# A change to a kernel

A Trainium2 kernel in Tile. Each change is traced through the code before it is run; then its result is given, and at the end why.

## The inputs

From the reference program:

~~~python
kernel_name = 'mk_seq_postln_d1_jaxref_r4_43dfb8'
~~~

The reference program's inputs, by name, type and shape:

~~~text
L0_attn_x: float32 [8, 1024, 256]
L0_attn_Wq: float32 [256, 1024]
L0_attn_bq: float32 [1024]
L0_attn_Wk: float32 [256, 1024]
L0_attn_bk: float32 [1024]
L0_attn_Wv: float32 [256, 1024]
L0_attn_bv: float32 [1024]
L0_attn_Wo: float32 [1024, 256]
L0_attn_bo: float32 [256]
L0_ffn_in_proj_w: float32 [768, 256]
L0_ffn_in_proj_b: float32 [768]
L0_ffn_out_proj_w: float32 [256, 256]
L0_ffn_out_proj_b: float32 [256]
L0_ffn_ln1_g: float32 [256]
L0_ffn_ln1_b: float32 [256]
L0_ffn_ln2_g: float32 [256]
L0_ffn_ln2_b: float32 [256]
L0_ffn_wg: float32 [256, 8]
L0_ffn_w1: float32 [8, 256, 1024]
L0_ffn_b1: float32 [8, 1024]
L0_ffn_w2: float32 [8, 1024, 256]
L0_ffn_b2: float32 [8, 256]
~~~

## The kernel

This version passes the check below. Parts that the changes do not touch are left out, as marked.

~~~python
from contextlib import ExitStack
import concourse.bass as bass
import concourse.tile as tile
from concourse import mybir
from concourse.masks import make_identity, make_upper_triangular
from concourse._compat import with_exitstack
FP = mybir.dt.float32
BF = mybir.dt.bfloat16
I32 = mybir.dt.int32
ET = mybir.EngineType
AF = mybir.ActivationFunctionType
ALU = mybir.AluOpType
AX = mybir.AxisListType
PSUM = bass.MemoryType.PSUM
P = 128
D = 256
DC = D // P
H1, C1 = 16, 64
HID = H1 * C1
L, N = 8, 1024
NT = L * N // P
NJ = N // P
E, FF = 8, 1024
FC = FF // P
CAP = L * N // E
PB = P // L
HW2 = 64
RW = 2 * D + 1
EARLY = 2
EPS = 1e-5
MASKED = 1e30
@with_exitstack
def fused_kernel(ctx: ExitStack, tc: tile.TileContext, a: dict, out: bass.AP):
    nc = tc.nc
    const = ctx.enter_context(tc.tile_pool(name="const", bufs=1))
    small = ctx.enter_context(tc.tile_pool(name="small", bufs=4))
    ident = const.tile([P, P], FP, name="ident")
    make_identity(nc, ident)
    mhalf = const.tile([P, 1], FP, name="mhalf")
    nc.gpsimd.memset(mhalf, -0.5)
    dram = ctx.enter_context(tc.tile_pool(name="dram", bufs=1, space=bass.MemoryType.DRAM))
    x1_d = dram.tile([L * N, D], FP, name="x1_d")
    lg_d = dram.tile([NJ, P, L, E], FP, name="lg_d")
    rows_d = dram.tile([L * N, RW], FP, name="rows_d")
    def norm_scalars(r, rs=None):
        st = small.tile([P, 6], FP, name="st")
        nc.vector.bn_stats(out=st, in_=r)
        mv = small.tile([P, 2], FP, name="mv")
        nc.vector.bn_aggr(out=mv, in_=st)
        ve = small.tile([P, 1], FP, name="ve")
        nc.gpsimd.tensor_scalar(ve, mv[:, 1:2], EPS, None, ALU.add)
        if rs is None:
            rs = small.tile([P, 1], FP, name="rs")
        nc.gpsimd.tensor_tensor(rs, ve, mhalf, ALU.pow)
        return mv[:, 0:1], rs
    both = ctx.enter_context(tc.tile_pool(name="both", bufs=1))
    share = {
        "wk": both.tile([P, DC, HID], FP, name="wk"),
        "wq": both.tile([P, DC, HID], FP, name="wq"),
        "wv": both.tile([P, DC, HID], FP, name="wv"),
        "bias": both.tile([P, 2, HID + 4 * E], FP, name="bias"),
        "V": both.tile([P, 2, H1, 4, 32], FP, name="V0"),
        "R": both.tile([P, 4, 8, C1], FP, name="R0"),
        "bqk": both.tile([P, 4], FP, name="bqk"),
        "in_b_v": both.tile([P, D + E], FP, name="row_in_b_v"),
        "wg": both.tile([P, DC, E], FP, name="wg"),
        "ww": both.tile([P, DC, 3, E], FP, name="ww"),
        "wrow": both.tile([P, 2, E], FP, name="wrow"),
        "mean": both.tile([P, E], FP, name="mean"),
        **{n: both.tile([P, DC], FP, name=f"col_{n}") for n in ("ln1_g", "ln1_b", "out_b")},
        "rep": both.tile([P, L, PB], BF, name="rep"),
        "other": both.tile([P, L, PB], BF, name="other"),
# ... lines 73 to 83 left out
    def matrix(t, axes):
        return t.rearrange(f"p {axes} -> p ({axes})")[:, : FC * D * (2 if axes == "j h u c" else 1)].rearrange("p (f d) -> p f d", d=D)
    V = matrix(share["V"], "j h u c")
# ... lines 87 to 92 left out
    late = ctx.enter_context(tc.tile_pool(name="late", bufs=1))
    keep = {
        "w12": late.tile([P, DC, E, D], FP, name="w12"),
        "acc": late.tile([P, E, D], FP, name="acc"),
        "hot": late.tile([P, E, NT], FP, name="hot"),
        "gain": late.tile([P, D], FP, name="gain"),
        "red": late.tile([P, NT], FP, name="red"),
# ... lines 100 to 104 left out
def constants(nc, late, keep):
    def new(name, shape):
        keep[name] = late.tile(shape, FP, name=name)
        return keep[name]
    def count(name, shape, pattern, base, step):
        nc.gpsimd.iota(
            new(name, shape), pattern=pattern, base=base, channel_multiplier=step, allow_small_or_imprecise_dtypes=True
        )
# ... lines 113 to 124 left out
def phase_a(tc, a, ident, x1_d, norm_scalars, share, view):
    nc = tc.nc
    G = 4
    NR = 4
# ... lines 129 to 153 left out
    with (
        tc.tile_pool(name="aw", bufs=1) as wp,
        tc.tile_pool(name="ax", bufs=2) as xp,
        tc.tile_pool(name="aone", bufs=1) as op,
        tc.tile_pool(name="atok", bufs=2) as tp,
        tc.tile_pool(name="apair", bufs=3, space=PSUM) as pq,
        tc.tile_pool(name="aps", bufs=1, space=PSUM) as pps,
        tc.manual_schedule(),
    ):
# ... lines 163 to 165 left out
        def load(t):
            xT = xp.tile([P, DC, P], FP, name="xT")
            nc.sync.dma_start(xT, xT_d[:, :, t * P : (t + 1) * P])
            xT_of[t] = xT
# ... lines 170 to 179 left out
        bv = wp.tile([P, HID // P], FP, name="bv")
        bv_c = a["bv"].rearrange("(c p) -> p c", p=P)
        for to, of, n in ((0, 0, 2), (2, 5, 3), (5, 2, 3)):
            nc.scalar.dma_start(bv[:, to : to + n], bv_c[:, of : of + n], allow_slow_non_contiguous=True)
        wo = wp.tile([P, HID // P, D], FP, name="wo")
        nc.sync.dma_start(wo, a["Wo"].rearrange("(c p) d -> p c d", p=P))
        bo = wp.tile([P, D], FP, name="bo")
        nc.scalar.dma_start(bo, a["bo"].partition_broadcast(P))
        spare = [[wp.tile([P, 2, 512], FP, name=f"e{i}{j}") for j in range(2)] for i in range(3)]
        sel = wp.tile([P, 4, 32], BF, name="sel")
        late = wp.tile([P, 32], BF, name="late")
# ... lines 191 to 199 left out
        HH = HID // 2
        lim = {}
        for n, big in (("hi", 3e38), ("lo", -3e38)):
            lim[n] = wp.tile([P, HH], BF, name=f"lim_{n}")
            nc.vector.memset(lim[n], big)
            nc.vector.memset(lim[n].rearrange("p (h c) -> p h c", c=C1)[:, :, 0:1], -big)
        odd = wp.tile([P, 1], FP, name="odd")
        nc.vector.tensor_reduce(odd, ident.rearrange("p (t s b) -> p s t b", s=2, b=4)[:, 1], AX.XY, ALU.add)
        minus = wp.tile([P, 4], FP, name="minus")
# ... lines 209 to 212 left out
        NV = 2 * H1 - TC // C1
        Rs, Ls, Vs = [], [], []
        for i in range(2):
            Ls.append(wp.tile([P, 16, 4, 32], FP, name=f"L{i}"))
            R = wp.tile([P, 4, 8, C1], FP, name=f"R{i}") if i else share["R"]
            nc.gpsimd.memset(R, 0.0)
            Rs.append(R)
            V = wp.tile([P, NV, 4, 32], FP, name=f"V{i}") if i else share["V"].rearrange("p j h u c -> p (j h) u c")[:, :NV]
# ... lines 221 to 224 left out
        def preset(i):
            nc.vector.tensor_copy(Ls[i], minus[:, None, :, None].to_broadcast([P, 16, 4, 32]))
        preset(0)
        event = wp.tile([1, 1], FP, name="event")
        wait = mybir.DependencyInfo(mybir.DependencyClass.Sync, mybir.DependencyReason.DATA)
        nd = wp.tile([P, 2, HID], FP, name="nd")
        Ss = [wp.tile([P, 4, 2 * G, C1], FP, name=f"S{i}") for i in range(2)]
        nc.gpsimd.memset(Ss[0][:, :, 2 * G - 2 :, 0:32], 0.0)
        nc.gpsimd.memset(Ss[1][:, :, :3, 0:32], 0.0)
        part = {w: wp.tile([P, 2, TC // 2], FP, name=f"part{w}") for w in (16, 8, 4, 2, 1)}
# ... lines 235 to 237 left out
        def shared(one):
            state["last"] = one
        def behind(one):
            tc.add_manual_dep(one.ins, state["last"].ins.name, wait, reason="shared port")
        def proj_k(t, half):
            if half == 0:
                state["k", t] = xp.tile([P, HID], FP, name="k")
            k = state["k", t]
            cols = slice(half * 512, half * 512 + 512)
            ps = pps.tile([P, 512], FP, name="ps")
            for c in range(DC):
                nc.tensor.matmul(ps, xT_of[t][:, c, :], w["k"][:, c, cols], start=c == 0, stop=c == DC - 1)
            nc.vector.tensor_tensor(k[:, cols], ps, bias["k"][:, cols], ALU.add)
        def proj_v(t, half):
            if half == 0:
                state["vT", t] = op.tile([P, HID // P, P], FP, name="vT")
            vT = state["vT", t]
            ps = pps.tile([P, 512], FP, name="ps")
# ... lines 256 to 271 left out
        def spread_v(t, ww, half):
            src = state["vT", t].rearrange("p i (w u a b) -> p i w u a b", w=2, u=4, a=4)
            for qd in (2 * half, 2 * half + 1):
                r, at, n = qd // 2, H1 * (qd % 2), 8 - qd % 2 * (2 + qd // 2)
                V = Vs[ww][:, at + r : at + r + 2 * n - 1 : 2].rearrange("p i u (a b) -> p i u a b", a=4)
                for aa in range(4):
                    shared(
                        nc.vector.tensor_copy(
                            V[32 * aa : 32 * aa + 32, :, :, aa, 0:4],
                            src[32 * qd : 32 * qd + 32, :n, ww, :, aa, :],
                        )
                    )
        def proj_q(t, half):
            qm = state["qm", t]
            cols = slice(half * 512, half * 512 + 512)
            ps = pps.tile([P, 512], FP, name="ps")
            for c in range(DC):
                nc.tensor.matmul(ps, xT_of[t][:, c, :], w["q"][:, c, cols], start=c == 0, stop=c == DC - 1)
            nc.vector.scalar_tensor_tensor(
                qm[:, 0, cols], ps, C1**-0.5, bias["q"][:, cols], ALU.mult, ALU.add
            )
        def extrema(t, half):
            if half == 0:
                state["qm", t] = xp.tile([P, 2, HID], FP, name="qm")
            k = state["k", t]
            cols = slice(half * HH, half * HH + HH)
            hi = state["qm", t][:, 1, cols]
            nc.vector.tensor_tensor_scan(hi, lim["hi"], k[:, cols], 0.0, ALU.min, ALU.max)
            lo = op.tile([P, HH], FP, name="lo")
            shared(nc.vector.tensor_tensor_scan(lo, lim["lo"], k[:, cols], 0.0, ALU.max, ALU.min))
            state["lo", t, half] = lo
        def products(t, half):
            qm = state["qm", t]
            cols = slice(half * HH, half * HH + HH)
            hi, lo = qm[:, 1, cols], state["lo", t, half]
            behind(nc.gpsimd.tensor_tensor(hi, hi, qm[:, 0, cols], ALU.mult))
            nc.gpsimd.tensor_tensor(lo, lo, qm[:, 0, cols], ALU.mult)
        def maxima(t, half):
            hi, lo = state["qm", t][:, 1, half * HH : half * HH + HH], state["lo", t, half]
            shared(nc.vector.tensor_tensor(hi, hi, lo, ALU.max))
        def build(t, r):
            ww, g = divmod(r, 2)
            cols = slice(g * 512, g * 512 + 512)
            tok = slice(64 * ww, 64 * ww + 64)
            R = Rs[r % 2].rearrange("(y b) c h i -> y b c (h i)", b=4)
            q = state["qm", t][tok].rearrange("(x b) s f -> x b s f", b=4)
            moved = []
            for b in range(4):
                moved.append((None, nc.gpsimd.dma_start(R[:, b, b, :], q[:, b, :, cols])))
            Lt = Ls[r % 2].rearrange("(u a s b) g c j -> u a s b g c j", u=4, a=4, s=2)
            k = state["k", t][tok].rearrange("(u a b) (g j) -> u a b g j", u=4, a=4, j=32)
            for u in range(4):
                for aa in range(4):
                    queue = nc.scalar if t + r == 0 and aa % 2 else nc.gpsimd if u == 3 and aa > 1 else nc.sync
                    one = queue.dma_start(
                        Lt[u, aa, 0, :, :, aa, :], k[u, aa, :, 16 * g : 16 * g + 16, :]
                    )
                    moved.append((u, one))
            state["moved"] = moved
        def gather(r):
            one = nc.gpsimd.memset(event, 0.0)
            for _, dma in state["moved"]:
                tc.add_manual_dep(one.ins, dma.ins.name, wait, reason="operands")
            state["ready", r % 2] = one, state["moved"]
        def scores(t, c, which):
            r = c // 2
            R, Lt = Rs[r % 2], Ls[r % 2]
            h0 = (c % 2) * G
            pair = [pq.tile([P, 2, 512], FP, name="pair") for _ in range(2)]
            bank = [pair[u // 2][:, u % 2, :] for u in range(4)]
            work = plan[c % 4][which]
            n = max(w[2] for w in work)
            starts, at = {}, 0
            for h, jb, m, mask in work:
                starts[h] = at
                at += 4 * m
            fill = [starts[w[0]] for w in work if w[3]]
            masked = [w[0] for w in work if w[3]]
            a0, a1 = fill[0], fill[-1] + 4 * n
            for h, jb, m, mask in sorted(work, key=lambda w: w[3]):
                if h == masked[0]:
                    for u in range(4):
                        pr = slice(32 * u, 32 * u + 32)
                        nc.tensor.matmul(
                            bank[u][:, a0:a1].rearrange("p (n i) -> p n i", i=n)[:, :, 0:32],
                            sel[pr].rearrange("p a j -> p (a j)"),
                            late[pr, None, :].to_broadcast([32, (a1 - a0) // n, 32]),
                            start=True,
                            stop=False,
                            skip_group_check=True,
                        )
                for u in range(4):
                    pr = slice(32 * u, 32 * u + 32)
                    one = nc.tensor.matmul(
                        bank[u][:, starts[h] : starts[h] + 4 * m].rearrange("p (b i) -> p b i", i=m),
                        Lt[pr, 2 * (h0 + h) + jb].rearrange("p a j -> p (a j)"),
                        R[pr, :, h0 + h, 64 - m :],
                        start=not mask,
                        stop=not mask or h == masked[-1],
                        skip_group_check=True,
                    )
                    ready, moved = state["ready", r % 2]
                    tc.add_manual_dep(one.ins, ready.ins.name, wait, reason="operands")
                    for part_, dma in moved:
                        if part_ is None or part_ == u:
                            tc.declare_no_dep(one.ins, dma.ins, reason="waited for by the event")
            es = spare.pop(0)
            for i in range(2):
                nc.scalar.activation(es[i][:, :, :at], pair[i][:, :, :at], AF.Exp)
            state["e", t, c, which] = es, starts
        def sums(t, c, which):
            ww, g = divmod(c, 4)
            h0 = g * G
            ps = pps.tile([P, 512], FP, name="sum")
            alone = which == "inner"
            heads = inner[g] if alone else (2 * which, 2 * which + 1)
            groups = (2,) if alone else (which, 2)
            spans, at = [], 0
            for h in heads:
                hp = h0 + h
                v = 2 * slot[hp // 2] + hp % 2
                todo = [(k, w) for k in groups for w in plan[g][k] if w[0] == h]
                width = max(w[2] for _, w in todo)
                dst = ps[:, at : at + 4 * width].rearrange("p (b i) -> p b i", b=4)
                spans.append((at, width))
                at += 4 * width
                for x, (k, (_, jb, n, _)) in enumerate(todo):
                    e, starts = state["e", t, c, k]
                    for u in range(4):
                        nc.tensor.matmul(
                            dst[32 * u : 32 * u + 32, :, width - n :],
                            Vs[ww][:, H1 * jb + v, u, :],
                            e[u // 2][:, u % 2, starts[h] : starts[h] + 4 * n].rearrange("p (b i) -> p b i", b=4),
                            start=x == 0,
                            stop=x == len(todo) - 1,
                            skip_group_check=True,
                        )
            last = alone or which == 1 and g not in inner
            if not alone:
                spare.append(state.pop(("e", t, c, which))[0])
            if last:
                spare.append(state.pop(("e", t, c, 2))[0])
            also = alone and c == 6 and t + 1 < NT
            if also:
                token_v_more(t + 1, ps, 2 * P)
            S = Ss[g // 2]
            to = G * (g % 2) + heads[0]
            pieces = [(0, 2)] if spans[0][1] == spans[1][1] else [(0, 1), (1, 1)]
            for x, nh in pieces:
                start, width = spans[x]
                nc.scalar.copy(
                    S[:, :, to + x : to + x + nh, C1 - width :].rearrange("p b h i -> p h b i"),
                    ps[:, start : start + 4 * nh * width].rearrange("p (h b i) -> p h b i", h=nh, b=4),
                )
            if also:
                token_v_more_out(t + 1, ps, 2 * P)
            if last and g % 2 == 1:
                state["back"] = ww, g
                if c != 1:
                    bring_back(t)
        def bring_back(t):
            ww, g = state["back"]
            S, h0 = Ss[g // 2], g * G
            tok = nd[64 * ww : 64 * ww + 64].rearrange("(x b) s f -> x b s f", b=4)
            Sx = S.rearrange("(x b) c h i -> x b c (h i)", b=8)
            cols = slice((h0 - G) * C1, (h0 + G) * C1)
            for b in range(4):
                nc.gpsimd.dma_start(tok[:, b, 0, cols], Sx[:, b, b, :])
            nc.gpsimd.dma_start(nd[64 * ww : 64 * ww + 64, 1, cols], Sx[:, 4])
        def token_v(t, ps):
            for i in range(2):
                nc.tensor.transpose(ps[:, (2 + i) * P : (3 + i) * P], state["vT", t][:, HID // P - 2 + i, :], ident)
            state["vt", t] = op.tile([P, TC], FP, name="vt")
            state["pv", t] = ps
        def token_v_more(t, ps, at):
            for x, (ch, r) in enumerate(((2, slice(96, 128)), (5, slice(0, 32)))):
                nc.tensor.matmul(
                    ps[:, at + 32 * x : at + 32 * x + 32],
                    state["vT", t][:, slot[ch], :],
                    ident[:, r],
                    start=True,
                    stop=True,
                )
        def token_v_more_out(t, ps, at):
            for x in range(2):
                nc.scalar.copy(
                    state["vt", t][:, (TC - 32) * x : (TC - 32) * x + 32], ps[:, at + 32 * x : at + 32 * x + 32]
                )
        def token_v_out(t):
            nc.scalar.copy(state["vt", t][:, 32 : TC - 32], state["pv", t][:, 2 * P :])
        def token_row(row, level, second):
            w, b, nb = level
            if w:
                return row.rearrange("p (b z i) -> p b z i", z=2, i=w)[:, b : b + nb, second, :]
            return row
        def token_tiles(t, n):
            tiles = []
            flat, at = None, 0
            for w, b, nb in levels[n]:
                if w > 1:
                    if flat is None:
                        size = sum(x * x * y for x, _, y in levels[n] if x > 1)
                        flat = (tp if n != "F" else op).tile([P, size], FP, name="s" if n != "F" else "s4")
                    s = flat[:, at : at + nb * w * w].rearrange("p (b i j) -> p b i j", b=nb, i=w)
                    at += nb * w * w
                else:
                    s = part[w][:, 1, :]
                    s = s[:, :, None] if w else s
                tiles.append(s)
            state["s", t, n] = flat, tiles
        def token_scores(t, n):
            token_tiles(t, n)
            for level, s in zip(levels[n], state["s", t, n][1]):
                w = level[0]
                k, q = token_row(state["k", t][:, own], level, 0), token_row(state["qm", t][:, 0, own], level, 1)
                if w > 1:
                    shape = [P, level[2], w, w]
                    k, q = k[:, :, None, :].to_broadcast(shape), q[:, :, :, None].to_broadcast(shape)
                shared(nc.vector.tensor_tensor(s, k, q, ALU.mult))
        def token_less(t, n):
            for level, s in zip(levels[n], state["s", t, n][1]):
                w = level[0]
                m = token_row(state["qm", t][:, 1, own], level, 1)
                if w > 1:
                    m = m[:, :, :, None].to_broadcast([P, level[2], w, w])
                one = nc.gpsimd.tensor_tensor(s, s, m, ALU.subtract)
                if level is levels[n][0]:
                    behind(one)
        def token_exp(t, n):
            flat, tiles = state["s", t, n]
            if flat is not None:
                nc.scalar.activation(flat, flat, AF.Exp)
            for level, s in zip(levels[n], tiles):
                if level[0] < 2:
                    nc.scalar.activation(s, s, AF.Exp)
        def token_weigh(t, n):
            work = list(zip(levels[n], state["s", t, n][1]))
            for level, s in work:
                if level[0] > 1:
                    nc.vector.tensor_reduce(token_place(level, 1), s, AX.X, ALU.add)
            for level, s in work:
                w, b, nb = level
                v = token_row(state["vt", t], level, 0)
                if w > 1:
                    to, v = s, v[:, :, None, :].to_broadcast([P, nb, w, w])
                else:
                    num = part[w][:, 0, :]
                    to = num[:, :, None] if w else num
                shared(nc.vector.tensor_tensor(to, s, v, ALU.mult))
        def token_place(level, z):
            w, b, nb = level
            return part[w][:, z, :].rearrange("p (b i) -> p b i", i=w)[:, b : b + nb, :]
        def token_sums(t, n):
            for level, s in zip(levels[n], state["s", t, n][1]):
                if level[0] > 1:
                    nc.vector.tensor_reduce(token_place(level, 0), s, AX.X, ALU.add)
        columns = (slice(0, T0), own, slice(T0 + TC, HID))
        def complete(t):
            both = nd[:, :, own]
            nc.vector.tensor_tensor(both, both, corner, ALU.add)
            for w, p in part.items():
                if w == 0:
                    continue
                rows = both.rearrange("p s (b z i) -> p s b z i", z=2, i=w)[:, :, :, 1, :]
                shared(
                    nc.vector.tensor_tensor(rows, rows, p.rearrange("p s (b i) -> p s b i", i=w), ALU.add)
                )
        def invert(t, n):
            if n == 0:
                state["att", t] = op.tile([P, HID], FP, name="att")
            cols = columns[n]
            nc.vector.reciprocal(state["att", t][:, cols], nd[:, 1, cols])
        def divide(t, n):
            att, cols = state["att", t], columns[n]
            shared(nc.vector.tensor_tensor(att[:, cols], att[:, cols], nd[:, 0, cols], ALU.mult))
        def store(t):
            nc.sync.dma_start(x1_d[t * P : (t + 1) * P, :], state["x1o", t])
        def turn(t):
            state["attT", t] = op.tile([P, HID // P, P], FP, name="attT")
            ps = pq.tile([P, 2, 512], FP, name="pair").rearrange("p a (c t) -> p (a c) t", t=P)
            for c in range(HID // P):
                nc.tensor.transpose(ps[:, c, :], state["att", t][:, c * P : (c + 1) * P], ident)
            nc.scalar.copy(state["attT", t], ps)
        def residual(t):
            xr = op.tile([P, D], FP, name="xr")
            nc.sync.dma_start(xr, x_d[:, t, :])
            state["xr", t] = xr
        def residual_bias(t):
            xr = state["xr", t]
            nc.gpsimd.tensor_tensor(xr, xr, bo, ALU.add)
        def output_v(t):
            ps = pps.tile([P, 512], FP, name="ps")
            if t + 1 < NT:
                token_v(t + 1, ps)
            if 0 < t <= NT:
                state["po", t - 1] = ps
                output(t - 1, 0)
        def output_o(t):
            if t > 0:
                output(t - 1, 1)
            if t + 1 < NT:
                token_v_out(t + 1)
        def output(t, half):
            attT, ps = state["attT", t], state["po", t]
            for c in range(4 * half, 4 * half + 4):
                nc.tensor.matmul(
                    ps[:, :D], attT[:, c, :], wo[:, c, :], start=c == 0, stop=c == HID // P - 1
                )
            if half == 1:
                r = op.tile([P, D], FP, name="r")
                nc.vector.tensor_tensor(r, ps[:, :D], state["xr", t], ALU.add)
                state["r", t] = r, norm_scalars(r)
        def normal(t):
            r, (mean, rs) = state["r", t]
            o = op.tile([P, D], FP, name="x1o")
            nc.vector.tensor_scalar(o, r, mean, rs, ALU.subtract, ALU.mult)
            state["x1o", t] = o
# ... lines 589 to 599 left out
                nc.sync.dma_start(share["in_b_v"][:, :D], a["in_b_v"].partition_broadcast(P))
            else:
                nc.sync.dma_start(view["x"][n - 1], x1_v[n - 1])
        def lead_mask():
            rep, other = share["rep"], share["other"]
            nc.vector.memset(rep, 0.0)
            nc.vector.memset(other, 0.0)
            for h in range(2):
                r = slice(h * HW2, h * HW2 + PB)
                nc.vector.tensor_copy(rep[r], ident[r, None, r].to_broadcast([PB, L, PB]))
                nc.vector.tensor_scalar(other[r], rep[r], -1.0, MASKED, ALU.add, ALU.mult)
            bqk = share["bqk"]
            nc.vector.tensor_scalar(bqk[:, 0:2], bqk[:, 0:2], HW2**-0.5, None, ALU.mult)
        def lead_logits():
            def column(n):
                return share[n][:, :, None].to_broadcast([P, DC, E])
            ww, wg, mean, wrow = (share[n] for n in ("ww", "wg", "mean", "wrow"))
            ones = share["wk"][:, 0, HID - P :]
            nc.vector.memset(ones, 1.0)
            w = ww[:, :, 0, :]
            nc.vector.tensor_tensor(w, wg, column("ln1_g"), ALU.mult)
            ps = pq.tile([P, 2, 512], FP, name="pair")
            for c in range(DC):
                nc.tensor.matmul(ps[:, 0, :E], ones, w[:, c, :], start=c == 0, stop=c == DC - 1)
            nc.vector.tensor_scalar(mean, ps[:, 0, :E], 1.0 / D, None, ALU.mult)
            nc.vector.tensor_tensor(w, w, mean[:, None, :].to_broadcast([P, DC, E]), ALU.subtract)
            nc.vector.tensor_copy(view["wi"][:, :, 3 * D :], w)
            nc.vector.tensor_tensor(ww[:, :, 1, :], w, column("out_b"), ALU.mult)
            nc.vector.tensor_tensor(ww[:, :, 2, :], wg, column("ln1_b"), ALU.mult)
            for c in range(DC):
                nc.tensor.matmul(
                    ps[:, 1, : 2 * E],
                    ones,
                    ww[:, c, 1:, :].rearrange("p k e -> p (k e)"),
                    start=c == 0,
                    stop=c == DC - 1,
                )
            nc.vector.tensor_copy(wrow, ps[:, 1, : 2 * E].rearrange("p (k e) -> p k e", k=2))
            nc.vector.tensor_copy(share["in_b_v"][:, D:], wrow[:, 0, :])
        def lead_turn(k):
            ps = pq.tile([P, 2, 512], FP, name="pair")
            for i in range(4):
                for c in range(DC):
                    n = 2 * (i % 2) + c
                    nc.tensor.transpose(
                        ps[:, i // 2, n * P : (n + 1) * P], view["x"][0][:, 4 * k + i, c * P : (c + 1) * P], ident
                    )
            for i in range(4):
                (nc.scalar.copy if i % 2 else nc.vector.tensor_copy)(
                    view["xT"][:, :, :, 4 * k + i, :],
                    ps[:, i // 2, (i % 2) * D : (i % 2 + 1) * D].rearrange("p (c b n) -> p c b n", c=DC, n=PB),
                )
        def lead_qk(c, which):
            xT = view["xT"].rearrange("p c b l n -> p c (b l n)")
            ch = which * DC + c
            ps = pq.tile([P, 2, 512], FP, name="pair")
            for half in range(2):
                for d in range(DC):
                    nc.tensor.matmul(
                        ps[:, half, :],
                        view["wi"][:, d, ch * P : (ch + 1) * P],
                        xT[:, d, half * 512 : half * 512 + 512],
                        start=d == 0,
                        stop=d == DC - 1,
                    )
            nc.scalar.activation(
                view["qk"][:, c, which, :],
                ps.rearrange("p h n -> p (h n)"),
                AF.Identity,
                bias=share["bqk"][:, ch : ch + 1],
                scale=1.0 if which else HW2**-0.5,
            )
        def lead_v(k):
            xT = view["xT"].rearrange("p c b l n -> p c b (l n)")
            ps = pq.tile([P, 2, 512], FP, name="pair")
            for b in range(2):
                for d in range(DC):
                    nc.tensor.matmul(
                        ps[:, b, : D + E],
                        xT[:, d, 2 * k + b, :],
                        view["wi"][:, d, 2 * D :],
                        start=d == 0,
                        stop=d == DC - 1,
                    )
            nc.vector.tensor_tensor(
                view["v"][:, 2 * k : 2 * k + 2, :],
                ps[:, :, : D + E],
                share["in_b_v"][:, None, :].to_broadcast([P, 2, D + E]),
                ALU.add,
            )
        lead = {
            (NT - 1, 1): [(lead_load, 0)],
            (NT - 1, 3): [(lead_load, 1), (lead_mask,)],
            (NT - 1, 5): [(lead_logits,)],
            (NT - 1, 6): [(lead_load, 2)],
            (NT, 0): [(lead_turn, 0), (lead_turn, 1)],
            (NT, 1): [(lead_qk, 0, 0)],
            (NT, 2): [(lead_qk, 0, 1)],
            (NT, 8): [
                (lead_v, 0),
                (lead_v, 1),
                (lead_qk, 1, 0),
                (lead_qk, 1, 1),
                (lead_v, 2),
                (lead_v, 3),
            ],
        }
        between = {
            0: ("+", proj_k, 0), 1: ("+", proj_k, 1), 2: ("+", proj_q, 0), 3: ("+", proj_q, 1),
            4: ("+", proj_v, 0), 5: ("+", proj_v, 1), 6: ("all", output_v), 7: ("all", output_o),
        }
        fill_a = {
            0: [("", spread_v, 1, 0), ("", spread_v, 1, 1)],
            2: [("-", residual)],
            3: [("", bring_back)],
            5: [("-", residual_bias)],
            6: [("", token_sums, "B"), ("+", token_scores, "A")],
        }
        middle = {
            0: [("", token_exp, "A")],
            2: [("", token_exp, "F")],
            3: [("", token_exp, "B")],
            4: [("", token_exp, "D")],
            6: [("", token_exp, "C")],
        }
        fill_b = {
            0: [
                ("", token_less, "F"), ("", token_less, "B"),
                ("-", invert, 0), ("-", invert, 2), ("+", extrema, 0),
            ],
            1: [("-", complete), ("", token_weigh, "A"), ("", token_scores, "D")],
            2: [
                ("+", products, 0), ("", token_less, "D"),
                ("-", invert, 1), ("", token_sums, "A"), ("-", divide, 0), ("-", divide, 1), ("-", divide, 2),
            ],
            3: [("", token_scores, "C"), ("+", maxima, 0), ("+", extrema, 1), ("", token_weigh, "F")],
            4: [
                ("-", turn), ("+", products, 1), ("", token_less, "C"),
                ("", token_sums, "F"), ("", token_weigh, "B"),
            ],
            5: [
                ("+", spread_v, 0, 0), ("+", spread_v, 0, 1), ("+", maxima, 1), ("--", normal),
                ("", token_weigh, "D"),
            ],
            6: [("", token_weigh, "C"), ("+", token_less, "A"), ("", token_sums, "C"), ("+", token_scores, "F")],
            7: [("+", token_scores, "B")],
        }
        def side(t, job):
            if job is None:
                return
            which, fn, *args = job
            tt = t + {"+": 1, "": 0, "-": -1, "--": -2, "all": 0}[which]
            if 0 <= tt < NT or which == "all":
                fn(tt, *args)
        proj_k(0, 0)
        extrema(0, 0)
        proj_q(0, 0)
        products(0, 0)
        maxima(0, 0)
        build(0, 0)
        gather(0)
        proj_k(0, 1)
        proj_q(0, 1)
        proj_v(0, 0)
        proj_v(0, 1)
        spread_v(0, 0, 0)
        spread_v(0, 0, 1)
        token_v(0, pps.tile([P, 512], FP, name="ps"))
        token_v_more(0, state["pv", 0], 0)
        token_v_more_out(0, state["pv", 0], 0)
        token_v_out(0)
        preset(1)
        extrema(0, 1)
        products(0, 1)
        maxima(0, 1)
        token_scores(0, "A")
        token_less(0, "A")
        token_scores(0, "F")
        token_scores(0, "B")
        before = None
        for t in range(NT + 1):
            live, more = t < NT, t + 1 < NT
            for c in range(8):
                mixed = c % 4 in inner
                first = inner[c % 4][0] == 0 if mixed else 0
                if live:
                    scores(t, c, 2)
                if c % 2 == 1 and (live and c < 7 or more):
                    gather((c + 1) // 2 % 4)
                if live and c % 2 == 0 and c < 6:
                    build(t, c // 2 + 1)
                elif c == 6 and more:
                    build(t + 1, 0)
                if before is not None:
                    sums(*before)
                    before = None
                if c == 6 and t + 2 < NT:
                    load(t + 2)
                if c == 7 and t > 1:
                    store(t - 2)
                for job in fill_a.get(c, ()):
                    side(t, job)
                for fn, *args in lead.get((t, c), ()):
                    fn(*args)
                if live:
                    scores(t, c, int(first))
                for job in middle.get(c, ()):
                    side(t, job)
                side(t, between.get(c))
                if live:
                    if c % 4 > 1:
                        sums(t, c - 1, "inner")
                    if not mixed:
                        scores(t, c, 1)
                        sums(t, c, 0)
                    before = (t, c, int(first) if mixed else 1)
                for job in fill_b.get(c, ()):
                    side(t, job)
        normal(NT - 1)
        store(NT - 1)
        for fn, *args in lead[NT, 8]:
            fn(*args)
def phase_b(tc, a, ident, x1_d, rows_d, lg_d, keep, norm_scalars, share, view):
    nc = tc.nc
    HW = 64
    B = P // L
    NB = P // B
    with (
        tc.tile_pool(name="bw", bufs=1) as wp,
        tc.tile_pool(name="bgroup", bufs=2) as gp,
        tc.tile_pool(name="bx", bufs=1) as xp,
        tc.tile_pool(name="bwork", bufs=2) as kp,
        tc.tile_pool(name="bsc", bufs=2, space=PSUM) as p2,
        tc.tile_pool(name="bps", bufs=1, space=PSUM) as p1,
        tc.tile_pool(name="bfill", bufs=3, space=PSUM) as pf,
        tc.manual_schedule(),
    ):
        wi, bqk, rep, other = view["wi"], share["bqk"], share["rep"], share["other"]
        ww, wrow = share["ww"], share["wrow"]
        rows = {"in_b_v": share["in_b_v"]}
        for n in ("out_b", "ln1_g", "ln1_b", "ln2_b"):
            rows[n] = wp.tile([P, D + E], FP, name=f"row_{n}")
            nc.scalar.dma_start(rows[n][:, :D], a[n].partition_broadcast(P))
        wout = wp.tile([P, DC, D + E], FP, name="wout")
        nc.sync.dma_start(wout[:, :, :D], a["out_wT"].rearrange("(c p) f -> p c f", p=P))
        outw = wp.tile([P, DC, D], FP, name="outw")
        nc.sync.dma_start(outw, a["out_w"].rearrange("(c p) f -> p c f", p=P))
        b1 = wp.tile([P, FC, E], FP, name="b1")
        nc.sync.dma_start(b1, a["b1T"].rearrange("(c p) e -> p c e", p=P))
        w12, acc = keep["w12"], keep["acc"]
        nc.gpsimd.memset(acc, 0.0)
        nc.sync.dma_start(acc[0:1].rearrange("p e d -> p (e d)"), a["b2"].rearrange("(o e) d -> o (e d)", o=1))
        G = {("x", 0): view["x"][0], ("x", 1): view["x"][1], ("qk", 0): view["qk"], ("v", 0): view["v"]}
        x1_v = x1_d.rearrange("(l j p) d -> j p l d", p=P, j=NJ)
        rows_v = rows_d.rearrange("(l j p) d -> j p l d", p=P, j=NJ)
        hot_v = keep["hot"].rearrange("p e (l j) -> p j l e", j=NJ)
        red_v = keep["red"].rearrange("p (l j) -> p j l", j=NJ)
        def beside():
            ps = pf.tile([P, 512], FP, name="fill")
            for k in range(DC):
                for c in range(DC):
                    nc.tensor.matmul(
                        ps[:, k * E : (k + 1) * E],
                        outw[:, c, k * P : (k + 1) * P],
                        ww[:, c, 0, :],
                        start=c == 0,
                        stop=c == DC - 1,
                    )
            nc.vector.tensor_copy(wout[:, :, D:], ps[:, : DC * E].rearrange("p (k e) -> p k e", k=DC))
        def load_x(j):
            G["x", j] = view["x"][j % 3] if j % 3 < 2 else xp.tile([P, L, D], FP, name="x")
            nc.sync.dma_start(G["x", j], x1_v[j])
        def turn_x(j, l0):
            if l0 == 0:
                G["xT", j] = view["xT"]
                G["qk", j] = xp.tile([P, DC, 2, N], FP, name="qk") if j % 2 else view["qk"]
            ps = pf.tile([P, 512], FP, name="fill")
# ... lines 877 to 887 left out
        def project_qk(j, c, which, half):
# ... lines 889 to 891 left out
            ps = pf.tile([P, 512], FP, name="fill")
# ... lines 893 to 903 left out
        def project_v(j, b):
            xT = G["xT", j].rearrange("p c b l n -> p c b (l n)")
            if b == 0:
                G["v", j] = xp.tile([P, NB, D + E], FP, name="v") if j % 2 else view["v"]
            ps = pf.tile([P, 512], FP, name="fill")
            for d in range(DC):
                nc.tensor.matmul(
                    ps[:, : D + E], xT[:, d, b, :], wi[:, d, 2 * D :], start=d == 0, stop=d == DC - 1
                )
            nc.vector.tensor_tensor(G["v", j][:, b, :], ps[:, : D + E], rows["in_b_v"], ALU.add)
            if b == NB - 1:
                move_logits(j)
        def move_logits(j):
            for l in range(L):
                nc.sync.dma_start(
                    lg_d[j].rearrange("(b n) l e -> l n b e", n=B)[l],
                    G["v", j][l * B : (l + 1) * B, :, D:],
                )
            G["lg", j] = xp.tile([P, L, E], FP, name="lg", bufs=2)
            nc.sync.dma_start(G["lg", j], lg_d[j])
        def scores(j, c, ib):
            qk = G["qk", j]
            sc = p2.tile([P, 2, 512], FP, name="sc")
# ... lines 927 to 947 left out
            mx = kp.tile([P, 8], FP, name="mx")
            nc.vector.tensor_reduce(mx, sc.rearrange("p h (b k) -> p (h b) k", b=4), AX.X, ALU.max)
            nc.vector.tensor_scalar(mx, mx, -1.0, None, ALU.mult)
            s = kp.tile([P, 8, P], FP, name="s")
            sm = kp.tile([P, 8], FP, name="sm")
            return sc, mx, s, sm
        def weights(state, half):
            sc, mx, s, sm = state
            for g in range(4 * half, 4 * half + 4):
                nc.scalar.activation(
                    s[:, g, :],
                    sc[:, g // 4, (g % 4) * P : (g % 4 + 1) * P],
                    AF.Exp,
                    bias=mx[:, g : g + 1],
                    accum_out=sm[:, g : g + 1],
                )
        def normed(state):
            sc, mx, s, sm = state
            nc.vector.reciprocal(sm, sm)
            nc.vector.tensor_tensor(s, s, sm[:, :, None].to_broadcast([P, 8, P]), ALU.mult)
        def turn_s(state):
            pt, s = state[0], state[2]
            for g in range(8):
                nc.tensor.transpose(pt[:, g // 4, (g % 4) * P : (g % 4 + 1) * P], s[:, g, :], ident)
            sT = kp.tile([P, 8, P], FP, name="sT")
            nc.scalar.copy(sT, pt)
            return sT
        def weighted(j, c, ib, sT):
            if c == 0 and ib == 0:
                G["oT", j] = gp.tile([P, DC, L, P], FP, name="oT")
            ps = pf.tile([P, 512], FP, name="fill")
# ... lines 979 to 993 left out
        def residual(j, l0):
            xb = kp.tile([P, 2, D], FP, name="xb")
            nc.gpsimd.tensor_tensor(
                xb, G["x", j][:, l0 : l0 + 2, :], rows["out_b"][:, None, :D].to_broadcast([P, 2, D]), ALU.add
            )
            G["xb", j, l0] = xb
        def output(j, l):
            if l == 0:
                G["rs", j] = gp.tile([P, L], FP, name="rs")
            if l % 2 == 0:
                G["r", j, l] = kp.tile([P, 2, D], FP, name="r"), G["xb", j, l], []
            r, xb, scalars = G["r", j, l - l % 2]
            r, xb = r[:, l % 2, :], xb[:, l % 2, :]
            ps = pf.tile([P, 512], FP, name="fill")
# ... lines 1008 to 1015 left out
        def normal(j, l0):
            r, _, sc = G["r", j, l0]
            yx = kp.tile([P, 2, 2 * D], FP, name="yx")
# ... lines 1019 to 1034 left out
        def over_experts(v):
            return v[:, :, None].to_broadcast([P, L, E])
        def exps(j):
            lg = G["lg", j]
            nc.vector.tensor_tensor(lg, lg, over_experts(G["rs", j]), ALU.mult)
            nc.vector.tensor_tensor(lg, lg, wrow[:, None, 1, :].to_broadcast([P, L, E]), ALU.add)
            top = kp.tile([P, L], FP, name="top")
            nc.vector.tensor_reduce(top, lg, AX.X, ALU.max)
            nc.vector.tensor_tensor(lg, lg, over_experts(top), ALU.subtract)
            nc.scalar.activation(lg, lg, AF.Exp)
        def choice(j):
            lg = G["lg", j]
            total = kp.tile([P, L], FP, name="total")
# ... lines 1048 to 1050 left out
            gate = kp.tile([P, L, 1], FP, name="gate")
# ... lines 1052 to 1058 left out
        def load_expert(e, piece, w1=True):
            f0 = piece * 2 * P
            G["we", e, piece] = []
            for n in ("w1", "w2") if w1 else ("w2",):
                w = kp.tile([P, 2, D], FP, name=n)
                src = a["w1T" if n == "w1" else n][e, f0 : f0 + 2 * P, :]
                nc.sync.dma_start(w, src.rearrange("(c p) d -> p c d", p=P))
                G["we", e, piece].append(w)
        def expert(e, piece):
            w1, w2 = G["we", e, piece]
            if piece == 0:
                G["pw", e] = p1.tile([P, 512], FP, name="pw")
# ... lines 1071 to 1088 left out
        def expert_bias(e, piece):
            for i in range(2):
                fc = piece * 2 + i
                nc.vector.scalar_tensor_tensor(
                    acc[:, e, :], G["we", e, piece][-1][:, i, :], b1[:, fc, e : e + 1], acc[:, e, :], ALU.mult, ALU.add
                )
        def fills(j):
            o = [[], [], [], []]
            nxt, prv = j + 1, j - 1
            N = nxt < NJ
            O = prv >= 0
            X = 0 <= j < E - EARLY
            def put(part, ok, fn, *args):
                if ok:
                    o[part].append((fn, *args))
# ... lines 1104 to 1115 left out
            put(0, N, project_qk, nxt, 0, 0, 0)
            put(0, O, normal, prv, 0)
            put(0, O, output, prv, 2)
            put(0, N, project_v, nxt, 0)
# ... lines 1120 to 1122 left out
            put(1, N, project_v, nxt, 1)
            put(1, O, normal, prv, 2)
            put(1, O, output, prv, 4)
            put(1, X, expert_bias, EARLY + j, 1)
# ... lines 1127 to 1130 left out
            put(1, N, project_v, nxt, 3)
            put(2, O, normal, prv, 4)
            put(2, O, output, prv, 6)
            put(2, N, project_qk, nxt, 0, 1, 1)
# ... lines 1135 to 1138 left out
            put(2, N, project_qk, nxt, 1, 0, 0)
            put(2, O and not last, normal, prv, 6)
            put(2, N, project_v, nxt, 6)
            put(3, N, project_v, nxt, 7)
# ... lines 1143 to 1146 left out
            put(3, O, choice, prv)
            put(3, last, normal, prv, 6)
            put(3, N, project_qk, nxt, 1, 1, 1)
            if j == NJ - 1:
# ... lines 1151 to 1155 left out
        before = None
# ... lines 1157 to 1160 left out
                def some(k):
                    for _ in range(k):
                        if work and not (n == 0 and before and work[0][0] is output):
                            fn, *args = work.pop(0)
                            fn(*args)
# ... lines 1166 to 1195 left out
def phase_c(tc, a, ident, rows_d, keep, out, view):
    nc = tc.nc
    ST = CAP // P
    Q = 4
    NQ = NT // Q
    with (
        tc.tile_pool(name="cone", bufs=1) as op,
        tc.tile_pool(name="cwork", bufs=4) as kp,
        tc.tile_pool(name="crow", bufs=6) as gp,
        tc.tile_pool(name="cnorm", bufs=3) as np_,
        tc.tile_pool(name="cp", bufs=3, space=PSUM) as pp,
        tc.tile_pool(name="cw", bufs=1, space=PSUM) as pw,
        tc.tile_pool(name="cq", bufs=4, space=PSUM) as pq,
        tc.manual_schedule(),
    ):
        hot, red, first, place = keep["hot"], keep["red"], keep["first"], keep["place"]
        flat = hot.rearrange("p e t -> p (e t)")
        def new(name, shape=(P, NT)):
            return op.tile(list(shape), FP, name=name)
        def tt(o, x, y, alu):
            nc.vector.tensor_tensor(o, x, y, alu)
        ex = {e: view["experts"][e % 3] for e in range(EARLY, EARLY + 3)}
        wait = mybir.DependencyInfo(mybir.DependencyClass.Sync, mybir.DependencyReason.DATA)
        def load(e, halves=(0, 1), behind=None):
            if 0 in halves:
                ex[e] = view["experts"][e % 3]
            for h in halves:
                fs = slice(h * FC // 2, (h + 1) * FC // 2)
                for w, n in zip(ex[e], ("w1T", "w2")):
                    one = nc.sync.dma_start(w[:, fs, :], a[n][e].rearrange("(c p) d -> p c d", p=P)[:, fs, :])
                    if behind is not None:
                        tc.add_manual_dep(one.ins, behind.ins.name, wait, reason="transfers in turn with the rows")
        halves = [(e, h) for e in range(EARLY + 4, E) for h in range(2)]
        def load_behind(q):
            if q % 2 == 0 and halves:
                e, h = halves.pop(0)
                load(e, (h,), st["turned", q])
        def expert(e, fc):
            w1, w2 = ex[e]
            if fc == 0:
                ex["w", e] = pw.tile([P, DC * D], FP, name="pw")
# ... lines 1237 to 1251 left out
        def some(k):
            for _ in range(k):
                if pieces:
                    expert(*pieces.pop(0))
        p_in = pp.tile([P, 512], FP, name="ps")
        nc.tensor.matmul(p_in, keep["before"], flat, start=True, stop=True)
        p_tot = pp.tile([P, 512], FP, name="ps")
# ... lines 1259 to 1272 left out
        p_over = pp.tile([P, 512], FP, name="ps")
        nc.tensor.matmul(p_over[:, :NT], keep["before"], over, start=True, stop=True)
# ... lines 1275 to 1298 left out
        ALL = [P, NT, E]
# ... lines 1300 to 1321 left out
        K, KD = 8, 2
        p_tok = pq.tile([P, 512], FP, name="pr")
        column = keep["column"]
        for k in range(NT // K):
            ts = slice(K * k, K * k + K)
            is_low = np_.tile([P, K, P], BF, name="is_low")
# ... lines 1328 to 1333 left out
            is_high = np_.tile([P, K, NT], BF, name="is_high")
# ... lines 1335 to 1340 left out
            both = np_.tile([P, K, 2, NT], BF, name="both")
# ... lines 1342 to 1361 left out
        token = op.tile([P, NT], I32, name="token")
# ... lines 1363 to 1369 left out
        gap = op.tile([1, 1], FP, name="gap")
        def gather(q, i):
            if i == 0:
                st["g", q] = gp.tile([P, Q, RW], FP, name="g")
            t = Q * q + i
            nc.gpsimd.indirect_dma_start(
                out=st["g", q][:, i, :],
                out_offset=None,
                in_=rows_d,
                in_offset=bass.IndirectOffsetOnAxis(ap=token[:, t : t + 1], axis=0),
            )
        def turned(q, pair):
            g = st["g", q]
            pt = pp.tile([P, 512], FP, name="ps")
# ... lines 1384 to 1389 left out
            xT = kp.tile([P, 4, P], FP, name="xT")
# ... lines 1391 to 1393 left out
        def product(q, pair):
            e = Q * q // ST
            xT = st["xT", q, pair]
            pr = pq.tile([P, 512], FP, name="pr")
# ... lines 1398 to 1416 left out
        def spread(q, k, i, row):
            turn = q + 1 + k
            if turn not in moments:
                moments[turn] = kp.tile([P, 2, Q, 2], FP, name="mv"), set()
            moments[turn][1].add(k)
            s6 = kp.tile([P, 6], FP, name="s6")
            nc.vector.bn_stats(out=s6, in_=row)
            nc.vector.bn_aggr(out=moments[turn][0][:, k, i, :], in_=s6)
        def blend(q, pair):
            g, pr = st["g", q], st["pr", q, pair]
            if pair == 0:
                st["gate", q] = kp.tile([P, Q], FP, name="gate")
                tt(st["gate", q], g[:, :, 2 * D], valid[:, Q * q : Q * q + Q], ALU.mult)
                st["z", q] = np_.tile([P, Q, D], FP, name="z")
# ... lines 1431 to 1441 left out
        def roots(turn):
            if turn in moments:
                mv, ks = moments[turn]
                mv = mv[:, min(ks) : max(ks) + 1]
                h = kp.tile([P, 2, Q], FP, name="h")[:, : len(ks)]
                nc.scalar.activation(h, mv[:, :, :, 1], AF.Sqrt, bias=keep["quarter"], scale=0.25)
                st["h", turn] = mv, h, min(ks)
        def scales(turn):
            if turn in moments:
                mv, h, k0 = st["h", turn]
                n = mv.shape[1]
                ve = kp.tile([P, 2, Q], FP, name="ve")[:, :n]
                rs = kp.tile([P, 2, Q], FP, name="rs")[:, :n]
                nm = kp.tile([P, 2, Q], FP, name="nm")[:, :n]
# ... lines 1456 to 1460 left out
                for k in range(n):
                    st["scale", k0 + k, turn - 1 - k0 - k] = rs[:, k], nm[:, k]
        def normed(k, q):
            src, dst = st["zn"[k], q], np_.tile([P, Q, D], FP, name="no"[k])
            rs, nm = st["scale", k, q]
            for i in range(Q):
                nc.scalar.activation(
                    dst[:, i, :], src[:, i, :], AF.Identity, bias=nm[:, i : i + 1], scale=rs[:, i : i + 1]
                )
            st["no"[k], q] = dst
        def join(q):
            n = st["n", q]
            tt(n, n, keep["gain"][:, None, :].to_broadcast([P, Q, D]), ALU.mult)
            tt(n, n, st["g", q][:, :, D : 2 * D], ALU.add)
            for i in range(Q):
                spread(q, 1, i, n[:, i, :])
# ... lines 1477 to 1521 left out
def kernel(**inputs):
# ... lines 1523 to 1551 left out
    aps = {
        n[len("in_") :]: nc.dram_tensor(n, w.shape, mybir.dt.from_np(w.dtype), kind="ExternalInput").ap()
        for n, w in arrays.items()
    }
    out = nc.dram_tensor("out", (L * N, D), FP, kind="ExternalOutput").ap()
# ... lines 1557 to 1561 left out
~~~

## The check

Each version is built for the chip and then run in the instruction-level simulator with its race detector on. The run must end, and the outputs must be finite and agree with the reference within bounds. A version can fail by a data race, a semaphore race, a deadlock, NaN or inf, wrong values, a read of memory that it has not written, or a refusal by the build. The simulator fills memory that was never written with NaN and refuses most reads of bytes that still belong to an earlier tile. Tile gives a tile its slot at its first write; tiles of one tag take their slots in the order in which the code first writes them, while other ready work may be reordered; a deadlock over slots is found when the kernel is built.

## Change 1, to the kernel above

~~~diff
--- before.py
+++ after.py
@@ -427,7 +427,7 @@
                 token_v_more_out(t + 1, ps, 2 * P)
             if last and g % 2 == 1:
                 state["back"] = ww, g
-                if c != 1:
+                if c > 3:
                     bring_back(t)
         def bring_back(t):
             ww, g = state["back"]
@@ -712,8 +712,8 @@
             0: [("", spread_v, 1, 0), ("", spread_v, 1, 1)],
             2: [("-", residual)],
             3: [("", bring_back)],
-            5: [("-", residual_bias)],
-            6: [("", token_sums, "B"), ("+", token_scores, "A")],
+            5: [("+", spread_v, 0, 0), ("+", maxima, 1), ("", token_less, "C"), ("-", residual_bias)],
+            6: [("+", token_scores, "A")],
         }
         middle = {
             0: [("", token_exp, "A")],
@@ -734,11 +734,11 @@
             ],
             3: [("", token_scores, "C"), ("+", maxima, 0), ("+", extrema, 1), ("", token_weigh, "F")],
             4: [
-                ("-", turn), ("+", products, 1), ("", token_less, "C"),
+                ("-", turn), ("+", products, 1), ("", bring_back),
                 ("", token_sums, "F"), ("", token_weigh, "B"),
             ],
             5: [
-                ("+", spread_v, 0, 0), ("+", spread_v, 0, 1), ("+", maxima, 1), ("--", normal),
+                ("", token_sums, "B"), ("+", spread_v, 0, 1), ("--", normal),
                 ("", token_weigh, "D"),
             ],
             6: [("", token_weigh, "C"), ("+", token_less, "A"), ("", token_sums, "C"), ("+", token_scores, "F")],
~~~

### Trace

1. Hunks in order.
 - `if c != 1` becomes `if c > 3`: `sums` for c=3 no longer issues `bring_back`. Touches `Ss[1]`, `nd`, `state["back"]`.
 - `fill_a[5]` gains `spread_v(t+1, 0, 0)`, `maxima(t+1, 1)` and `token_less(t, "C")`. Touches `Vs[0]`, `vT`, `qm`, `lo`, tag `s`.
 - `fill_a[6]` loses `token_sums "B"`.
 - `fill_b[4]` swaps `token_less "C"` for `bring_back`.
 - `fill_b[5]` loses the first `spread_v` and `maxima`, and gains `token_sums "B"`.

2. Does `bring_back` still see the right pair? The c=3 result is finished by `sums(*before)` with (t,3,1) at the start of c=4, which sets `state["back"] = 0, 3`. In c=4 only `sums(t,4,0)` follows, and with g=0 it does not reach the assignment. The next assignment is for c=5, inside iteration 6. At `fill_b[4]` the pair is therefore (0,3): `Ss[1]`, rows 0..63, columns 512..1023. The c=1 pair still goes through `fill_a[3]`. c=5 and c=7 exceed 3 and stay immediate. At t=NT, `side` rejects `""`. Each pair is moved exactly once.

3. Is `Ss[1]` overwritten before the delayed read? Its next writers are the c=6 sums, issued in iteration 7. `nd` is read by `invert`, `complete` and `divide` of t in iterations 0..2 of t+1. The delay ends long before, and Tile orders both edges. Closed by `before = (t, c, ...)` and `sums(t, c - 1, "inner")`, which put the c=6 sums in iteration 7.

4. Does the `maxima(t+1,1)` move keep its inputs? `extrema(t+1,1)` is in `fill_b[3]`, `proj_q(t+1,1)` in `between[3]`, and `products(t+1,1)` in `fill_b[4]`. All precede `fill_a[5]`. The reader `build(t+1,0)` is at c=6. Order holds.

5. `token_less(t,"C")`: scores at `fill_b[3]`, subtraction now at `fill_a[5]`, exp at `middle[6]`. `behind(one)` waits for `state["last"]`, the `maxima` just issued on Vector, whose GpSimd producer is already ahead on that queue. No wait points forward, so no cycle.

6. `token_sums(t,"B")`: `token_weigh "B"` is at `fill_b[4]`, the reduction at `fill_b[5]`. With tag `s` at two slots, `token_scores(t+1,"A")` at `fill_a[6]` needs B's slot. The last B reader now comes earlier, which relaxes that demand. `levels` is left out, but the order against both neighbours is printed.

7. `spread_v(t+1,0,0)`: is `Vs[0]` free? Its last reader for t is the c=3 sums at the start of c=4. Iteration 5 uses `Vs[1]` (ww=1). The destination is free.

8. Is its source complete? `src = state["vT", t]...` is read as `src[32 * qd : 32 * qd + 32, :n, ww, :, aa, :]`. For half 0: qd=0 gives r=0, at=0, n=8; qd=1 gives n=6. Chunks 0..7 and 0..5 are read, tokens 0..63. The spread's half selects partitions 0..63, not chunks.
 The producer is `between` 4 `("+", proj_v, 0)` and 5 `("+", proj_v, 1)`. In iteration 5 the code runs `fill_a`, then `scores`, `middle`, and only then `between.get(c)`. At t=0, c=5, `spread_v(1,0,0)` is traced after `proj_v(1,0)` and before `proj_v(1,1)`.

9. How much does `proj_v(1,0)` write? Its body is partly left out. Printed: `vT` is [128, 8, 128] = 1024 columns and each call has one `ps` of 512, so a call that fills one bank covers half of `vT`. A split by chunks (4 × 128 tokens) leaves chunks 4..7 missing. A split by tokens (8 × 64) would leave tokens 0..63 ready, and the read would be legal. The printed lines do not settle this. The full-width `[P, HID // P, P]` layout and per-chunk `bv` fit the chunk split better, as do the column halves of `proj_k` and `proj_q`.

10. Consequence under the chunk split: `vT` comes from `op`, `bufs=1`, so tile 1 takes tile 0's bytes at `proj_v(1,0)`. Chunks 4..7 of the new tile have no write when the Vector copy is traced. No dependency of this copy points to a write traced later, so the copy meets bytes that still hold `vT` of tile 0. The old place, `fill_b[5]`, came after both halves.

11. Other places: at t=NT-1 the `"+"` jobs drop out, and at t=NT only `residual_bias(NT-1)` remains in slot 5. `spread_v(t+1,0,1)` at `fill_b[5]` has both projections ahead of it. No operand changed engine or memory.

12. Weighing: the delayed `bring_back` and the token moves close. The first spread passes ahead of the second value projection while reading all eight chunks of partitions 0..31. The forecast is a refused read of `vT` for tile 1, in iteration t=0, c=5. The remaining doubt is the unseen split inside `proj_v`.

Verdict before the run: it reads memory that it has not written, or goes out of bounds (chance of passing: 27 in 100).

### Result

The version read memory that it had not written, or went out of bounds.

~~~text
RuntimeError: Attempt to read data for sbuf tensor vT_778 (id: 69) accessed memory that's potentially conflicting with
  - vT_233 (line 253, id: 58)
~~~

## Trying a fix

Step 10 found it: `vT_778` (id 69) is tile 1's value tile, and `vT_233` (id 58), from the `op.tile` call at line 253, is tile 0's. The first spread needs both `proj_v` halves; `fill_b[5]` is the first list after the second half.

~~~diff
--- before.py
+++ after.py
@@ -713,5 +713,5 @@
             2: [("-", residual)],
             3: [("", bring_back)],
-            5: [("+", spread_v, 0, 0), ("+", maxima, 1), ("", token_less, "C"), ("-", residual_bias)],
+            5: [("+", maxima, 1), ("", token_less, "C"), ("-", residual_bias)],
             6: [("+", token_scores, "A")],
         }
@@ -739,5 +739,5 @@
             ],
             5: [
-                ("", token_sums, "B"), ("+", spread_v, 0, 1), ("--", normal),
+                ("", token_sums, "B"), ("+", spread_v, 0, 0), ("+", spread_v, 0, 1), ("--", normal),
                 ("", token_weigh, "D"),
             ],
~~~

Both spreads of tokens 0 to 63 now follow `proj_v(t+1,1)`, so every chunk of `vT` has been written before the copies. No tile is added. The delayed `bring_back` and `token_less`, earlier `maxima`, and moved `token_sums` stay. What remains is a fault that the refused read hid, such as a semaphore race from the changed order of `state["last"]` or the later transfers of `Ss[1]`; the printed order suggests none. Chance of passing: 85 in 100.

The patched version passed the check.

The run confirms that with both spreads in `fill_b[5]` the refused read is gone and no fault hidden behind it shows; the patched version was not run on a chip. The patch cures the fault and gives up only the spread's early place. That "every chunk of `vT` has been written" rests on the left-out body of `proj_v`. No run tested the kept moves one by one.

## Why change 1 failed

The rule that decides the case is that in most reads, this Vector copy among them, all the bytes touched need an earlier write through the same tile; a write to another part of the tile is not enough. It comes from the stated check. Before the change, the order of the lists protected these lines: `side(t, between.get(c))` runs before `fill_b`, where the spread stood. A chip would likely be harmed (not run): nothing in the code makes the copy wait for a write traced later, so for the part of `vT` not yet written `V` would receive the previous tile's values.

The trace in hindsight. The forecast of the trace was right. Step 8 decided it, placing the spread between the two projections, and step 10 followed it to the refused read. The results settle part of the doubt in step 9: `proj_v(t+1, 0)` alone does not cover what the spread reads. That chunks 4..7 are the missing ones stays a guess, since the body of `proj_v` is left out; step 6 likewise rests on the unseen `levels`.

Two steps are false in part. Step 4 calls `build(t+1,0)` the reader of what `maxima(t+1,1)` writes. With r=0, g is 0 and that build reads columns 0..511 of `qm`, while this `maxima` writes columns 512..1023. The first build that reads them is `build(t+1,1)`, at c=0 of the next t, which is later still, so the order holds. Step 11 says "at t=NT only `residual_bias(NT-1)` remains in slot 5"; that holds for `fill_a[5]` alone, since `("--", normal)` in `fill_b[5]` also runs, with tt = NT-2. Neither touches the fault.

The patched version keeps the delayed `bring_back` and `token_less`, the earlier `maxima`, and the moved `token_sums`, which steps 2 to 6 closed.

To carry over. When a job is moved between the lists of a software-pipelined loop, place it against the jobs that fill its source, those of the same iteration included: where a tile is produced in two calls, a reader of anything that the second call writes must be traced after the second.
